# A change to a kernel

A Trainium2 kernel in Tile for eight cores. Each change is traced through the code before it is run; then its result is given, and at the end why.

## The inputs

From the reference program:

~~~python
kernel_name = 'mk_macaron_d1_jaxref_r8_3621d6'
_drawn_inputs = setup_float32
def setup_float32(seed: int=0):
    np.random.seed(seed)
    _w = jnp.asarray
    def _L0_attn_setup():
        import jax, jax.numpy as jnp
        import numpy as np
        B, N, DE, H, DH = (2, 128, 128, 16, 64)
        DK = H * DH
        MIN_EXP = -30.0
        EPS = 0.0001
        key = jax.random.key(0)
        ks = jax.random.split(key, 8)
        def g(i, shape, sc=1.0):
            return jax.random.normal(ks[i], shape, jnp.float32) * sc
        freqs = 10000.0 ** (-np.arange(DH // 2, dtype=np.float64) / (DH // 2))
        omega = jnp.asarray(np.tile(freqs[None, :], (H, 1)), jnp.float32)
        return {'x': g(0, (B, N, DE)), 'Wq': g(1, (DE, 2 * DK), 1.0 / np.sqrt(DE)), 'Wk': g(2, (DE, 2 * DK), 1.0 / np.sqrt(DE)), 'Wv': g(3, (DE, 2 * DK), 1.0 / np.sqrt(DE)), 'Wo': g(4, (2 * DK, DE), 1.0 / np.sqrt(2 * DK)), 'omega': omega, 'mu_raw': g(5, (H,)) - 2.0, 'sigma_raw': g(6, (H,)), 'eta_raw': jnp.ones((H,), jnp.float32), 'gamma_raw': jnp.ones((H,), jnp.float32), 'tau': jnp.ones((H,), jnp.float32), 'nu_raw': jnp.ones((H,), jnp.float32) * 4.0}
    _L0_attn_in = _L0_attn_setup()
    def _L0_ffn_setup():
        import jax, jax.numpy as jnp
        import numpy as np
        B, S, D = (4, 256, 128)
        E, K = (8, 2)
        H = 176
        key = jax.random.key(0)
        kx, kr, k1, k2, k3 = jax.random.split(key, 5)
        s = 0.02
        return {'x': jax.random.normal(kx, (B, S, D), dtype=jnp.float32), 'w_router': jax.random.normal(kr, (E, D), dtype=jnp.float32) * s, 'w1': jax.random.normal(k1, (E, D, H), dtype=jnp.float32) * s, 'w2': jax.random.normal(k2, (E, H, D), dtype=jnp.float32) * s, 'w3': jax.random.normal(k3, (E, D, H), dtype=jnp.float32) * s}
    _L0_ffn_in = _L0_ffn_setup()
    _d = {'L0_attn_x': _L0_attn_in['x'], 'L0_attn_Wq': _L0_attn_in['Wq'], 'L0_attn_Wk': _L0_attn_in['Wk'], 'L0_attn_Wv': _L0_attn_in['Wv'], 'L0_attn_Wo': _L0_attn_in['Wo'], 'L0_attn_omega': _L0_attn_in['omega'], 'L0_attn_mu_raw': _L0_attn_in['mu_raw'], 'L0_attn_sigma_raw': _L0_attn_in['sigma_raw'], 'L0_attn_eta_raw': _L0_attn_in['eta_raw'], 'L0_attn_gamma_raw': _L0_attn_in['gamma_raw'], 'L0_attn_tau': _L0_attn_in['tau'], 'L0_attn_nu_raw': _L0_attn_in['nu_raw'], 'L0_ffn_w_router': _L0_ffn_in['w_router'], 'L0_ffn_w1': _L0_ffn_in['w1'], 'L0_ffn_w2': _L0_ffn_in['w2'], 'L0_ffn_w3': _L0_ffn_in['w3']}
    _x0 = _d['L0_attn_x']
    _d['L0_attn_x'] = jax.random.normal(jax.random.fold_in(jax.random.key(0), 1), (8, 512, 128), dtype=_x0.dtype)
    del _x0
    return _d
def setup_float32(seed=0):
    import zlib
    import numpy as np
    out = dict(_drawn_inputs(seed))
    spreads = {'L0_attn_eta_raw': (1.0, 0.6),
     'L0_attn_gamma_raw': (1.0, 0.6),
     'L0_attn_tau': (1.0, 0.2),
     'L0_attn_nu_raw': (4.0, 0.6)}
    factors = {'L0_ffn_w_router': 8.0, 'L0_ffn_w1': 8.0, 'L0_ffn_w2': 8.0, 'L0_ffn_w3': 8.0}
    for name, (base, spread) in spreads.items():
        noise = np.random.default_rng([zlib.crc32(name.encode()), seed]).standard_normal(out[name].shape)
        drawn = base * np.exp(spread * noise) if base else spread * noise
        out[name] = jnp.asarray(drawn.astype(out[name].dtype))
    for name, factor in factors.items():
        out[name] = (out[name] * factor).astype(out[name].dtype)
    return out
def setup_inputs():
    return {k: jnp.asarray(v).astype(jnp.bfloat16) for k, v in setup_float32(0).items()}
~~~

## The kernel

This version passes the check below.

~~~python
import math
import concourse.bass as bass
import concourse.tile as tile
from concourse import mybir
A = mybir.ActivationFunctionType
O = mybir.AluOpType
F32, BF, F32R, I32 = mybir.dt.float32, mybir.dt.bfloat16, mybir.dt.float32r, mybir.dt.int32
GROUPS = [list(range(8))]
C8 = ("core_a", "core_b", "hbm")
NG = 4
MAGIC = 12582912.0
TWO_PI = 2.0 * math.pi
PI_HI = 6.28125
PI_LO = TWO_PI - PI_HI
def input_shard_spec():
    spec = {"L0_attn_x": (None, C8, None), "L0_attn_omega": (C8, None)}
    for n in ("mu_raw", "sigma_raw", "eta_raw", "gamma_raw", "tau", "nu_raw"):
        spec["L0_attn_" + n] = (C8,)
    return spec
def kernel(tc, ins, outs):
    nc = tc.nc
    V, S, P, T = nc.vector, nc.scalar, nc.gpsimd, nc.tensor
    out = outs[0]
    x = ins["L0_attn_x"]
    from contextlib import ExitStack
    EN = mybir.EngineType
    ACT, PE_, DVE_, POOL_ = EN.Activation, EN.PE, EN.DVE, EN.Pool
    with ExitStack() as es:
        es.enter_context(tc.manual_schedule(engines={ACT, PE_, DVE_, POOL_}))
        cst = es.enter_context(tc.tile_pool(name="cst", bufs=1))
        wk = es.enter_context(tc.tile_pool(name="wk", bufs=2))
        wk1 = es.enter_context(tc.tile_pool(name="wk1", bufs=1))
        wk3 = es.enter_context(tc.tile_pool(name="wk3", bufs=3))
        px = es.enter_context(tc.tile_pool(name="px", bufs=3, space=bass.MemoryType.PSUM))
        pt = es.enter_context(tc.tile_pool(name="pt", bufs=2, space=bass.MemoryType.PSUM))
        pm = es.enter_context(tc.tile_pool(name="pm", bufs=2, space=bass.MemoryType.PSUM))
        py = es.enter_context(tc.tile_pool(name="py", bufs=1, space=bass.MemoryType.PSUM))
        def mmt(shape, dtype=F32):
            return pm.tile(shape, dtype, name="mm", tag="mm")
        xb = cst.tile([128, NG, 128], BF, name="xb")
        w1 = cst.tile([128, 8, 176], BF, name="w1")
        w3 = cst.tile([128, 8, 176], BF, name="w3")
        w2 = cst.tile([128, 11, 128], BF, name="w2")
        prm = cst.tile([128, 6, 2], BF, name="prm")
        omrow = cst.tile([1, 2, 2, 32], BF, name="omrow")
        wr_b = cst.tile([8, 128], BF, name="wr_b")
        wq = cst.tile([128, 2, 128], BF, name="wq")
        wkk = cst.tile([128, 2, 128], BF, name="wkk")
        wv = cst.tile([128, 2, 128], BF, name="wv")
        wo = cst.tile([128, 2, 128], BF, name="wo")
        nc.sync.dma_start(out=xb[:], in_=x[:, :, :].rearrange("(g b) f d -> g (b f) d", g=NG).rearrange("g p d -> p g d"))
        nc.scalar.dma_start(out=wr_b[:], in_=ins["L0_ffn_w_router"][:, :])
        names = ("mu_raw", "sigma_raw", "eta_raw", "gamma_raw", "nu_raw", "tau")
        def load_param(eng, k):
            eng.dma_start(out=prm[:, k, :], in_=ins["L0_attn_" + names[k]][:].unsqueeze(0).to_broadcast([128, 2]))
        nc.sync.dma_start(out=w1[:], in_=ins["L0_ffn_w1"][:, :, :].rearrange("e d h -> d e h"))
        nc.scalar.dma_start(out=w3[:], in_=ins["L0_ffn_w3"][:, :, :].rearrange("e d h -> d e h"))
        om_d = ins["L0_attn_omega"]
        nc.sync.dma_start(out=omrow[:], in_=om_d[:, :].unsqueeze(0).unsqueeze(2).to_broadcast([1, 2, 2, 32]))
        load_param(nc.sync, 5)
        nc.sync.dma_start(out=w2[:], in_=ins["L0_ffn_w2"][:, :, :].rearrange("e h d -> (e h) d").rearrange("(c p) d -> p c d", p=128))
        pid = nc.sync.partition_id()
        for t, n in ((wq, "Wq"), (wkk, "Wk"), (wv, "Wv")):
            nc.sync.dma_start(out=t[:], in_=ins["L0_attn_" + n][:, :].rearrange("d (c k) -> d c k", c=2)[:, :, bass.ds(pid * 128, 128)])
        nc.sync.dma_start(out=wo[:], in_=ins["L0_attn_Wo"][:, :].rearrange("(c k) d -> k c d", c=2)[bass.ds(pid * 128, 128), :, :])
        S.preload_act_table_set("natural_log_exp_and_others")
        identf = cst.tile([128, 128], F32, name="identf")
        identb = cst.tile([128, 128], BF, name="identb")
        load_param(nc.gpsimd, 0)
        load_param(nc.gpsimd, 1)
        P.memset(identf[:], 0.0)
        P.affine_select(out=identf[:], in_=identf[:], pattern=[[-1, 128]], compare_op=O.not_equal, fill=1.0, base=0, channel_multiplier=1)
        for k in range(2, 5):
            load_param(nc.gpsimd, k)
        iot = wk.tile([128, 512], I32, name="iot", tag="L")
        sgn = cst.tile([128, 1], F32, name="sgn")
        V.memset(sgn[:], 1.0)
        for h in range(2):
            V.memset(sgn[64 * h + 32 : 64 * h + 64, :], -1.0)
        io = wk.tile([128, 2, 512], I32, name="io", tag="L")
        sel = cst.tile([128, 2, 2], BF, name="sel")
        V.memset(sel[:], 0.0)
        for h in range(2):
            V.memset(sel[64 * h : 64 * h + 64, 0, h : h + 1], 1.0)
            V.memset(sel[64 * h : 64 * h + 64, 1, h : h + 1], 0.25)
        mhalf = cst.tile([128, 1], F32, name="mhalf")
        V.memset(mhalf[:], -0.5)
        ebase = cst.tile([128, 1], F32, name="ebase")
        V.memset(ebase[:], math.e)
        halfpi = cst.tile([128, 1], F32, name="halfpi")
        V.memset(halfpi[:], math.pi / 2)
        onesb = cst.tile([128, 128], BF, name="onesb")
        V.memset(onesb[:], 1.0)
        cen = cst.tile([128, 128], BF, name="cen")
        V.tensor_copy(identb[:], identf[:])
        V.tensor_scalar(cen[:], identf[:], -1.0 / 128.0, None, O.add)
        AX = mybir.AxisListType.X
        def layernorm(srcs, dsts):
            n = len(srcs)
            st = wk.tile([128, 4, 6], F32, name="ln_st")
            mv = wk.tile([128, 4, 2], F32, name="ln_mv")
            rs = wk.tile([128, 4], F32, name="ln_rs")
            for k in range(n):
                V.bn_stats(out=st[:, k, :], in_=srcs[k])
            for k in range(n):
                V.bn_aggr(out=mv[:, k, :], in_=st[:, k, :])
            V.tensor_scalar(rs[:, 0:n], mv[:, 0:n, 1], 1e-5, None, O.add)
            yield
            P.tensor_tensor(out=rs[:, 0:n], in0=rs[:, 0:n], in1=mhalf[:].to_broadcast([128, n]), op=O.pow)
            yield
            for k in range(n):
                V.tensor_scalar(dsts[k], srcs[k], mv[:, k, 0:1], rs[:, k : k + 1], O.subtract, O.mult)
            yield
        def ffn_route(srcs, xTb, gt, pool_exp):
            n = len(srcs)
            xn = wk1.tile([128, 4, 128], F32, name="f_xn")
            yield from layernorm(srcs, [xn[:, k, :] for k in range(n)])
            pT = mmt([128, n, 128])
            for k in range(n):
                T.transpose(pT[:, k, :], xn[:, k, :], identf[:])
            xTf = wk1.tile([128, 4, 128], F32, name="f_xTf")
            yield
            V.tensor_copy(xTf[:, 0:n, :], pT[:])
            if pool_exp:
                V.tensor_copy(xTb, xTf[:, 0:n, :])
            else:
                S.copy(xTb, pT[:])
            yield
            pl = mmt([128, n, 8])
            for k in range(n):
                T.matmul(pl[:, k, :], xTf[:, k, :], wrT[:])
            lg = wk.tile([128, 4, 8], F32, name="f_lg")[:, 0:n, :]
            V.tensor_copy(lg, pl[:])
            yield
            top = wk.tile([128, 4, 8], F32, name="f_top")
            for k in range(n):
                V.max(top[:, k, :], lg[:, k, :])
            ex = wk.tile([128, 4, 8], F32, name="f_ex")[:, 0:n, :]
            df = wk.tile([128, 4, 8], F32, name="f_df")[:, 0:n, :]
            sm = wk.tile([128, 4], F32, name="f_sm")[:, 0:n]
            V.tensor_tensor(out=df, in0=lg, in1=top[:, 0:n, 0:1].to_broadcast([128, n, 8]), op=O.subtract)
            if pool_exp:
                P.tensor_tensor(out=ex, in0=ebase[:].unsqueeze(2).to_broadcast([128, n, 8]), in1=df, op=O.pow)
            else:
                S.activation(ex, df, A.Exp)
            V.tensor_tensor(out=gt, in0=lg, in1=top[:, 0:n, 1:2].to_broadcast([128, n, 8]), op=O.is_ge)
            yield
            V.reduce_sum(out=sm, in_=ex, axis=AX)
            V.tensor_tensor(out=gt, in0=gt, in1=ex, op=O.mult)
            V.reciprocal(sm, sm)
            V.tensor_scalar(sm, sm, 0.5, None, O.mult)
            V.tensor_tensor(out=gt, in0=gt, in1=sm.unsqueeze(2).to_broadcast([128, n, 8]), op=O.mult)
            yield
        TSETS = ((0, 2), (2, 5), (5, 8), (8, 11))
        def ffn_experts(n, xTb, gt, wa, wb, finish, po, first=True, scl=None, lag=3):
            hg = wk.tile([128, 4, 1408], BF, name="f_hg", tag="DG")
            late1, late2 = [], []
            def tr(k, c):
                lo, hi = TSETS[c]
                ph = mmt([128, hi - lo, 128], BF)
                for j in range(lo, hi):
                    T.transpose(ph[:, j - lo, :], hg[:, k, 128 * j : 128 * j + 128], identb[:])
                hT = wk3.tile([128, 3, 128], BF, name="f_hT", bufs=5)
                if (scl is None and (k + c) % 4 != 3) or (scl is not None and (k < n - 1 or c == 0)):
                    S.copy(hT[:, 0 : hi - lo, :], ph[:])
                else:
                    V.tensor_copy(hT[:, 0 : hi - lo, :], ph[:])
                late2.append((k, c, hT))
            def w2mm(k, c, hT):
                lo, hi = TSETS[c]
                for j in range(lo, hi):
                    T.matmul(po[:, k, :], hT[:, j - lo, :], w2[:, j, :], start=(first and k == 0 and j == 0), stop=(k == n - 1 and j == 10), skip_group_check=True)
                if c == 3:
                    finish(k, po[:, k, :])
            def pgate(c, k):
                pg = pt.tile([128, 352], F32, name="pg", tag="pp")
                T.matmul(pg[:], xTb[:, k, :], wa[:, 2 * c : 2 * c + 2, :].rearrange("p e h -> p (e h)"))
                sg = wk3.tile([128, 352], F32, name="f_sg")
                S.activation(sg[:], pg[:], A.Silu, scale=1.0 if scl is None else scl[:, k : k + 1])
                return sg
            items = [(c, k) for c in range(4) for k in range(n)] if scl is None else [(c, k) for k in range(n) for c in range(4)]
            nxt = pgate(*items[0])
            for i, (c, k) in enumerate(items):
                if True:
                    sg = nxt
                    if i + 1 < len(items):
                        nxt = pgate(*items[i + 1])
                    pu = px.tile([128, 352], F32, name="pu", tag="xp")
                    T.matmul(pu[:], xTb[:, k, :], wb[:, 2 * c : 2 * c + 2, :].rearrange("p e h -> p (e h)"))
                    for e in range(2):
                        V.scalar_tensor_tensor(
                            out=hg[:, k, 352 * c + 176 * e : 352 * c + 176 * e + 176],
                            in0=pu[:, 176 * e : 176 * e + 176],
                            scalar=gt[:, k, 2 * c + e : 2 * c + e + 1],
                            in1=sg[:, 176 * e : 176 * e + 176],
                            op0=O.mult,
                            op1=O.mult,
                        )
                    late1.append((k, c))
                    if len(late1) > lag:
                        tr(*late1.pop(0))
                    if late2 and late2[0][1] == 0 and k < n - 1 and scl is not None and len(late2) < 4:
                        pass
                    else:
                        while len(late2) > 2:
                            w2mm(*late2.pop(0))
                    yield
            while late1:
                tr(*late1.pop(0))
                if len(late2) > 1:
                    w2mm(*late2.pop(0))
                yield
            while late2:
                w2mm(*late2.pop(0))
            yield
        def run(gen):
            for _ in gen:
                pass
        def exchange(dst, src, **pat):
            with tc.collective(replica_groups=GROUPS, shared_outs=[dst], sems=1) as cc:
                inc = cc.remote_dma_broadcast_einops(dst, src, remote_sem=cc.sems[0], **pat)
                cc.wait_inc(cc.sems[0], inc, acquire=[dst])
        dtf = cst.tile([128, 2, 512], F32, name="dtf")
        xTb1 = cst.tile([128, NG, 128], F32R, name="xTb1")
        gt1 = cst.tile([128, NG, 8], F32, name="gt1")
        x1 = cst.tile([128, NG, 128], F32, name="x1")
        wr_ = wk.tile([128, 2, 8, 176], F32R, name="w13r", tag="DG")
        CS = cst.tile([128, 2, 512], BF, name="CS")
        ang = wk1.tile([128, 512], F32, name="ang", tag="M1")
        rn = wk1.tile([128, 512], F32, name="rn", tag="M2")
        mv1 = cst.tile([128, 4, 2], F32, name="mv1")
        rs1 = cst.tile([128, 4], F32, name="rs1")
        st = wk.tile([128, 4, 6], F32, name="ln_st")
        pT = mmt([128, NG, 128], BF)
        for g in range(NG):
            T.transpose(pT[:, g, :], xb[:, g, :], identb[:])
        xTr = wk1.tile([128, NG, 128], BF, name="xTr", tag="SQ")
        S.copy(xTr[:], pT[:])
        ps = mmt([128, 8], BF)
        T.transpose(ps[:], wr_b[:], identb[0:8, 0:8])
        for g in range(NG):
            V.bn_stats(out=st[:, g, :], in_=xb[:, g, :])
        wrT_b = cst.tile([128, 8], BF, name="wrT_b")
        V.tensor_copy(wrT_b[:], ps[:])
        wrT = cst.tile([128, 8], F32, name="wrT")
        for g in range(NG):
            V.bn_aggr(out=mv1[:, g, :], in_=st[:, g, :])
        V.tensor_scalar(rs1[:], mv1[:, :, 1], 1e-5, None, O.add)
        P.tensor_tensor(out=rs1[:], in0=rs1[:], in1=mhalf[:].to_broadcast([128, 4]), op=O.pow)
        P.iota(iot[:], pattern=[[1, 512]], base=0, channel_multiplier=0)
        pc = px.tile([128, 512], F32, name="pc", tag="xp")
        T.matmul(pc[:], cen[:], xTr[:].rearrange("p g t -> p (g t)"))
        pl = pt.tile([128, NG + 1, 8], F32, name="pl", tag="pp")
        T.matmul(pl[:, NG, :], onesb[:], wrT_b[:])
        for g in range(NG):
            T.matmul(pl[:, g, :], xTr[:, g, :], wrT_b[:])
        warm = px.tile([128, 512], F32, name="warm", tag="xp")
        for _ in range(5):
            T.matmul(warm[:], identb[:], xTr[:].rearrange("p g t -> p (g t)"))
        pom = mmt([128, 1])
        T.matmul(pom[:], omrow[:].rearrange("o h s d -> o (h s d)"), onesb[0:1, 0:1])
        em = cst.tile([128, 2], F32, name="em")
        ab = cst.tile([128, 4, 2], F32, name="ab")
        S.copy(xTb1[:].rearrange("p g t -> p (g t)"), pc[:])
        for c in range(4):
            P.tensor_copy(wr_[:, 1, 2 * c : 2 * c + 2], w3[:, 2 * c : 2 * c + 2])
        S.activation(em[:], prm[:, 0, :], A.Exp, scale=-1.0)
        S.copy(wr_[:, 0, 0:2], w1[:, 0:2])
        lg = wk.tile([128, 4, 8], F32, name="f_lg")
        top = wk.tile([128, 4, 8], F32, name="f_top")
        ex = wk.tile([128, 4, 8], F32, name="f_ex")
        df = wk.tile([128, 4, 8], F32, name="f_df")
        sm1 = wk.tile([128, 4], F32, name="f_sm")
        B8 = [128, 4, 8]
        V.tensor_tensor(out=lg[:], in0=mv1[:, :, 0:1].to_broadcast(B8), in1=pl[:, NG : NG + 1, :].to_broadcast(B8), op=O.mult)
        V.tensor_tensor(out=lg[:], in0=pl[:, 0:NG, :], in1=lg[:], op=O.subtract)
        for g in range(NG):
            V.max(top[:, g, :], lg[:, g, :])
        V.tensor_tensor(out=df[:], in0=lg[:], in1=top[:, :, 0:1].to_broadcast(B8), op=O.subtract)
        V.tensor_tensor(out=df[:], in0=df[:], in1=rs1[:].unsqueeze(2).to_broadcast(B8), op=O.mult)
        S.activation(ex[:], df[:], A.Exp)
        S.preload_act_table_set("silu_and_others")
        V.tensor_copy(wr_[:, 0, 2:4], w1[:, 2:4])
        V.tensor_tensor(out=gt1[:], in0=lg[:], in1=top[:, :, 1:2].to_broadcast(B8), op=O.is_ge)
        V.reduce_sum(out=sm1[:], in_=ex[:], axis=AX)
        V.tensor_tensor(out=gt1[:], in0=gt1[:], in1=ex[:], op=O.mult)
        V.reciprocal(sm1[:], sm1[:])
        V.scalar_tensor_tensor(out=sm1[:], in0=sm1[:], scalar=0.5, in1=rs1[:], op0=O.mult, op1=O.mult)
        V.tensor_tensor(out=gt1[:], in0=gt1[:], in1=sm1[:].unsqueeze(2).to_broadcast(B8), op=O.mult)
        V.tensor_copy(wr_[:, 0, 4:6], w1[:, 4:6])
        V.tensor_copy(wr_[:, 0, 6:8], w1[:, 6:8])
        om = cst.tile([128, 1], F32, name="om")
        V.tensor_tensor(out=om[:], in0=pom[:], in1=sgn[:], op=O.mult)
        V.tensor_scalar(ang[:], iot[:], om[:], None, O.mult)
        V.tensor_scalar(rn[:], ang[:], 1.0 / TWO_PI, MAGIC, O.mult, O.add)
        P.iota(io[:, 0, :], pattern=[[-1, 512]], base=384, channel_multiplier=1)
        P.iota(io[:, 1, :], pattern=[[1, 512]], base=0, channel_multiplier=-1)
        P.tensor_copy(wrT[:], wrT_b[:])
        mu = cst.tile([128, 2], F32, name="mu")
        nmu = cst.tile([128, 2], F32, name="nmu")
        sp = cst.tile([128, 4, 2], F32, name="sp")
        mask = cst.tile([128, 128], F32, name="mask")
        P.memset(mask[:], 0.0)
        P.affine_select(out=mask[:], in_=mask[:], pattern=[[-1, 128]], compare_op=O.is_ge, fill=-1e20, base=0, channel_multiplier=1)
        P.tensor_scalar(dtf[:], io[:], 0.0, None, O.max)
        def gathered(k):
            return (xT0[:, k] if k < 2 else xT1[:, k - 2]).rearrange("p r f -> p (r f)")
        xT0 = cst.tile([128, 2, 8, 64], BF, name="xT0")
        xT1 = cst.tile([128, 6, 8, 64], BF, name="xT1")
        st1 = cst.tile([128, 4, 6], F32, name="st1")
        mvs = cst.tile([128, 4, 2], F32, name="mvs")
        rss = cst.tile([128, 4], F32, name="rss")
        def share(g0, g1, dst):
            n = g1 - g0
            for k in range(g0, g1):
                V.bn_aggr(out=mvs[:, k, :], in_=st1[:, k, :])
            V.tensor_scalar(rss[:, g0:g1], mvs[:, g0:g1, 1], 1e-5, None, O.add)
            P.tensor_tensor(out=rss[:, g0:g1], in0=rss[:, g0:g1], in1=mhalf[:].to_broadcast([128, n]), op=O.pow)
            yield
            xn = wk.tile([128, 3, 128], BF, name="a_xn")
            for k in range(n):
                V.tensor_scalar(xn[:, k, :], x1[:, g0 + k, :], mvs[:, g0 + k, 0:1], rss[:, g0 + k : g0 + k + 1], O.subtract, O.mult)
            yield
            pT = mmt([128, n, 128], BF)
            for k in range(n):
                T.transpose(pT[:, k, :], xn[:, k, :], identb[:])
            mine = cst.tile([128, 2 * n, 64], BF, name=f"mine{g0}")
            V.tensor_copy(mine[:].rearrange("p b f -> p (b f)"), pT[:].rearrange("p n t -> p (n t)"))
            exchange(dst[:], mine[:], repeat="R p b f -> S p b R f")
        def finish1(k, po):
            V.tensor_tensor(out=x1[:, k, :], in0=po, in1=xb[:, k, :], op=O.add)
            V.bn_stats(out=st1[:, k, :], in_=x1[:, k, :])
        share0 = share(0, 1, xT0)
        share1 = share(1, 4, xT1)
        e1 = ffn_experts(NG, xTb1, gt1, wr_[:, 0], wr_[:, 1], finish1, py.tile([128, 4, 128], F32, name="po", tag="yp"), scl=rs1)
        rmu = cst.tile([128, 2], F32, name="rmu")
        nA = cst.tile([128, 2], F32, name="nA")
        AB = cst.tile([128, 2], F32, name="AB")
        ncoef = cst.tile([128, 2], F32, name="ncoef")
        cz = cst.tile([128, 2], F32, name="cz")
        rc = cst.tile([128, 2], F32, name="rc")
        rc32 = cst.tile([128, 2], F32, name="rc32")
        nrc = cst.tile([128, 2], F32, name="nrc")
        chain = iter((
            lambda: V.tensor_scalar(em[:], em[:], 1.0, None, O.add),
            lambda: V.reciprocal(mu[:], em[:]),
            lambda: V.tensor_scalar(mu[:], mu[:], 1e-4, None, O.add),
            lambda: V.tensor_scalar(nmu[:], mu[:], -1.0, None, O.mult),
            lambda: V.reciprocal(rmu[:], mu[:]),
            lambda: V.tensor_scalar(rmu[:], rmu[:], -0.5, None, O.mult),
            lambda: V.tensor_scalar(sp[:], prm[:, 1:5, :], 0.0, None, O.max),
        ))
        def step1(n):
            for _ in range(n):
                next(e1)
                next(chain, lambda: None)()
        cls, tmp = {}, {}
        def tables_a(h, j):
            hs = slice(h, h + 1)
            if j == 0:
                cls[h] = wk.tile([128, 2, 512], F32, name="cl", tag=("RO", "cl")[h])
            P.tensor_scalar(cls[h][:, j, :], dtf[:, j, :], nmu[:, hs], -30.0, O.mult, O.max)
        step1(2)
        V.tensor_scalar(rn[:], rn[:], -MAGIC, None, O.add)
        step1(2)
        V.scalar_tensor_tensor(out=ang[:], in0=rn[:], scalar=-PI_HI, in1=ang[:], op0=O.mult, op1=O.add)
        step1(1)
        tables_a(0, 0)
        step1(1)
        V.scalar_tensor_tensor(out=ang[:], in0=rn[:], scalar=-PI_LO, in1=ang[:], op0=O.mult, op1=O.add)
        step1(2)
        V.tensor_scalar(ang[:], ang[:], 3.1415925, -3.1415925, O.min, O.max)
        step1(1)
        next(share0)
        tables_a(0, 1)
        tables_a(1, 0)
        tables_a(1, 1)
        step1(1)
        next(share0)
        step1(2)
        run(share0)
        M = cst.tile([128, 256], BF, name="M")
        wvT = cst.tile([128, 2, 128], BF, name="wvT")
        S.activation(CS[:, 1, :], ang[:], A.Sin)
        step1(1)
        psv = mmt([128, 256], BF)
        for c in range(2):
            T.transpose(psv[:, 128 * c : 128 * c + 128], wv[:, c, :], identb[:])
        V.tensor_copy(wvT[:].rearrange("p c d -> p (c d)"), psv[:])
        S.activation(ang[:], ang[:], A.Abs)
        step1(1)
        for h in range(2):
            r = slice(64 * h, 64 * h + 64)
            psM = mmt([128, 128])
            for c in range(2):
                T.matmul(psM[:], wvT[r, c, :], wo[r, c, :], start=(c == 0), stop=(c == 1))
            V.tensor_copy(M[:, 128 * h : 128 * h + 128], psM[:])
            if h == 0:
                S.activation(CS[:, 0, :], ang[:], A.Sin, scale=-1.0, bias=halfpi[:])
            step1(1)
        EK = cst.tile([128, 2, 512], F32R, name="EK")
        EI = cst.tile([128, 2, 512], F32R, name="EI")
        RT = cst.tile([128, 2, 512], F32, name="RT")
        RA = cst.tile([128, 2, 512], F32, name="RA")
        TT = cst.tile([128, 2, 512], F32, name="TT")
        def tables_e(h):
            cl = cls[h]
            S.activation(EK[:, h, :], cl[:, 1, :], A.Exp)
            S.activation(EI[:, h, :], cl[:, 0, :], A.Exp, scale=-1.0)
        def tables_c(h):
            hs = slice(h, h + 1)
            cl = cls[h]
            e2 = wk.tile([128, 512], F32, name="e2", tag="G")
            S.activation(e2[:], cl[:, 0, :], A.Exp, scale=2.0)
            lv = wk.tile([128, 512], F32, name="lv", tag="L")
            S.activation(lv[:], e2[:], A.Ln, scale=nA[:, hs], bias=AB[:, hs])
            P.tensor_tensor(out=e2[:], in0=cl[:, 0, :], in1=lv[:], op=O.subtract)
            tmp[h] = (e2, lv)
        def tables_b(h):
            hs = slice(h, h + 1)
            e2, lv = tmp[h]
            S.activation(RT[:, h, :], e2[:], A.Exp, bias=nlnu[:, hs])
            P.tensor_copy(RA[:, h, 0:128], RT[:, h, 384:512])
            P.tensor_copy(RA[:, h, 128:512], RT[:, h, 128:512])
        def tables_d(h):
            hs = slice(h, h + 1)
            e2, lv = tmp[h]
            V.tensor_scalar(TT[:, h, :], lv[:], rc32[:, hs], None, O.mult)
            V.scalar_tensor_tensor(out=TT[:, h, 384:512], in0=mask[:], scalar=nrc[:, hs], in1=TT[:, h, 384:512], op0=O.mult, op1=O.add)
        S.activation(ab[:], prm[:, 1:5, :], A.Abs)
        S.preload_act_table_set("natural_log_exp_and_others")
        nlnu = cst.tile([128, 2], F32, name="nlnu")
        OFF = [0, 1024, 128, 512]
        NU = 16
        B = {}
        U = {}
        f4 = "p c j t -> p (c j) t"
        class Batch:
            pass
        def proj(b, k):
            if k == 0:
                B[b] = Batch()
                B[b].QK = wk.tile([128, 2, 2, 512], BF, name="QK")
                B[b].p = [None] * 4
            xt = gathered(b)
            j, c = divmod(k, 2)
            B[b].p[k] = mmt([128, 512])
            T.matmul(B[b].p[k][:], (wq, wkk)[j][:, c, :], xt)
        def proj_e(b, k):
            j, c = divmod(k, 2)
            S.activation(B[b].QK[:, c, j, :], B[b].p[k][:], A.Copy, scale=(1.0, -2.0)[j])
        def vproj(b, half):
            if half == 0:
                B[b].Vp = wk3.tile([128, 4, 256], BF, name="Vp", bufs=4)
                B[b].pv = [None, None]
            xt = gathered(b)
            p1 = mmt([128, 512])
            for k in range(2):
                J = 2 * half + k
                T.matmul(p1[:, 256 * k : 256 * k + 256], xt[:, 128 * J : 128 * J + 128], M[:])
            B[b].pv[half] = p1
        def vproj_e(b, half):
            S.copy(B[b].Vp[:, 2 * half : 2 * half + 2, :].rearrange("p j m -> p (j m)"), B[b].pv[half][:])
        def squares(b, k):
            if k == 0:
                B[b].SQ = wk1.tile([128, 2, 2, 512], BF, name="SQ")
            j, c = divmod(k, 2)
            P.tensor_tensor(out=B[b].SQ[:, c, j, :], in0=B[b].QK[:, c, j, :], in1=B[b].QK[:, c, j, :], op=O.mult)
        def norms(b):
            B[b].pn = mmt([128, 2, 4, 2])
            for j in range(2):
                for I in range(4):
                    for c in range(2):
                        T.matmul(B[b].pn[:, j, I, :], B[b].SQ[:, c, j, 128 * I : 128 * I + 128], sel[:, j, :], start=(c == 0), stop=(c == 1))
        def norms_e(b):
            B[b].nrm = wk.tile([128, 2, 4, 2], F32, name="nrm")
            V.tensor_copy(B[b].nrm[:], B[b].pn[:])
        def diag(b, h, j):
            if h == 0 and j == 0:
                B[b].DG = wk.tile([128, 2, 2, 4, 128], F32R, name="DG")
            P.tensor_tensor(
                out=B[b].DG[:, h, j, :, :],
                in0=identf[:].unsqueeze(1).to_broadcast([128, 4, 128]),
                in1=B[b].nrm[:, j, :, h].unsqueeze(2).to_broadcast([128, 4, 128]),
                op=O.mult,
            )
        def rope_mul(b, k):
            m = wk1.tile([128, 2, 2, 512], BF, name=f"M{k + 1}")
            if k == 0:
                B[b].m = []
            B[b].m.append(m)
            V.tensor_tensor(out=m[:].rearrange(f4), in0=B[b].QK[:].rearrange(f4), in1=CS[:, k, :].unsqueeze(1).to_broadcast([128, 4, 512]), op=O.mult)
        def rope_add(b, k):
            if k == 0:
                B[b].RO = wk.tile([128, 2, 2, 512], BF, name="RO")
                V.tensor_tensor(out=B[b].RO[:, 0], in0=B[b].m[0][:, 0], in1=B[b].m[1][:, 1], op=O.subtract)
            else:
                V.tensor_tensor(out=B[b].RO[:, 1], in0=B[b].m[0][:, 1], in1=B[b].m[1][:, 0], op=O.add)
        ROWS = (((0, 2), 0), ((3,), 512), ((1,), 1024))
        def scores(u, between=None):
            b, h = divmod(u, 2)
            RO, DG = B[b].RO, B[b].DG
            hp = slice(64 * h, 64 * h + 64)
            U[u] = Batch()
            U[u].bk = []
            for rows, o0 in ROWS:
                bk = px.tile([128, 512], F32, name="xp", tag="xp")
                w = 0
                for I in rows:
                    n = 128 * (I + 1)
                    X = bk[:, w : w + n]
                    w += n
                    T.matmul(X, DG[:, h, 0, I, :], EI[:, h, 512 - n : 512], start=True, stop=False, skip_group_check=True)
                    for c in range(2):
                        T.matmul(X, RO[hp, c, 0, 128 * I : 128 * I + 128], RO[hp, c, 1, 0:n], start=False, stop=False, skip_group_check=True)
                    for J in range(I + 1):
                        d = I - J
                        T.matmul(X[:, 128 * J : 128 * J + 128], EK[:, h, 128 * d : 128 * d + 128], DG[:, h, 1, J, :], start=False, stop=(J == I), skip_group_check=True)
                U[u].bk.append((bk, w, RA[:, h, :] if len(rows) == 2 else RT[:, h, 512 - w : 512], o0))
                if between is not None and o0 < 1024:
                    between(o0 // 512)
        def maha(u):
            L = U[u].L = wk.tile([128, 1280], F32, name="L")
            for bk, w, tab, o0 in U[u].bk:
                V.scalar_tensor_tensor(out=L[:, o0 : o0 + w], in0=bk[:, 0:w], scalar=0.0, in1=tab, op0=O.max, op1=O.mult)
        def logs(u):
            S.activation(U[u].L[:], U[u].L[:], A.Ln, bias=1.0)
        def logits(u):
            h = u % 2
            L = U[u].L
            U[u].mx = wk.tile([128, 4], F32, name="mx")
            for I in (3, 2, 1, 0):
                n = 128 * (I + 1)
                sl = slice(OFF[I], OFF[I] + n)
                V.tensor_tensor_reduce(out=L[:, sl], in0=L[:, sl], in1=TT[:, h, 512 - n : 512], scale=ncoef[:, h : h + 1], scalar=3.0e38, op0=O.add, op1=O.min, accum_out=U[u].mx[:, I : I + 1])
        def exps(u, rows):
            if rows[0] == 3:
                U[u].Pb = wk.tile([128, 1280], BF, name="Pb")
                U[u].sm = wk.tile([128, 4], F32, name="sm")
            for I in rows:
                n = 128 * (I + 1)
                sl = slice(OFF[I], OFF[I] + n)
                S.activation(U[u].Pb[:, sl], U[u].L[:, sl], A.Exp, bias=U[u].mx[:, I : I + 1], scale=-1.0, accum_out=U[u].sm[:, I : I + 1])
        def recip(u):
            V.reciprocal(U[u].sm[:], U[u].sm[:])
        def diag_r(u):
            U[u].DR = wk.tile([128, 4, 128], BF, name="DR")
            P.tensor_tensor(out=U[u].DR[:], in0=identf[:].unsqueeze(1).to_broadcast([128, 4, 128]), in1=U[u].sm[:].unsqueeze(2).to_broadcast([128, 4, 128]), op=O.mult)
        JS = ((0,), (1, 3), (2,))
        def ptrans(u, k):
            if k == 0:
                U[u].pp, U[u].PT = {}, {}
            pp = U[u].pp[k] = pt.tile([128, 512], F32, name="pp", tag="pp")
            w = 0
            for J in JS[k]:
                for I in range(J, 4):
                    T.matmul(pp[:, w : w + 128], U[u].Pb[:, OFF[I] + 128 * J : OFF[I] + 128 * J + 128], U[u].DR[:, I, :])
                    w += 128
        def ptrans_e(u, k):
            PT = U[u].PT[k] = wk3.tile([128, 512], BF, name="PT", bufs=4)
            w = sum(512 - 128 * J for J in JS[k])
            if k == 2:
                V.tensor_copy(PT[:, 0:w], U[u].pp[k][:, 0:w])
            else:
                S.copy(PT[:, 0:w], U[u].pp[k][:, 0:w])
        def values(u, k):
            b, h = divmod(u, 2)
            if h == 0 and k == 0:
                B[b].yp = py.tile([128, 512], F32, name="yp", tag="yp")
            w = 0
            for J in JS[k]:
                n = 512 - 128 * J
                T.matmul(B[b].yp[:, 128 * J : 512], B[b].Vp[:, J, 128 * h : 128 * h + 128], U[u].PT[k][:, w : w + n], start=(h == 0 and J == 0), stop=(h == 1 and J == 2), skip_group_check=True)
                w += n
        ysrc = {}
        yrcv = [cst.tile([128, 8, 2, 64], BF, name=f"yrcv{g}") for g in range(NG)]
        def y_out(b):
            g, bb = divmod(b, 2)
            if bb == 0:
                ysrc[g] = wk.tile([128, 2, 8, 64], BF, name="ysrc")
            V.tensor_copy(ysrc[g][:, bb, :, :].rearrange("p r f -> p (r f)"), B[b].yp[:])
            if bb == 1:
                exchange(yrcv[g][:], ysrc[g][:], rearrange="R p b S f -> S p R b f")
        x2 = cst.tile([128, NG, 128], F32, name="x2")
        xTb2 = cst.tile([128, NG, 128], BF, name="xTb2")
        gt2 = cst.tile([128, NG, 8], F32, name="gt2")
        ob = cst.tile([128, NG, 128], BF, name="ob")
        def route2(g0, g1, pool_exp):
            for g in range(g0, g1):
                pr = mmt([128, 128])
                for r in range(8):
                    T.matmul(pr[:], yrcv[g][:, r].rearrange("p b f -> p (b f)"), identb[:], start=(r == 0), stop=(r == 7))
                V.tensor_tensor(out=x2[:, g, :], in0=pr[:], in1=x1[:, g, :], op=O.add)
            yield
            yield from ffn_route([x2[:, g, :] for g in range(g0, g1)], xTb2[:, g0:g1, :], gt2[:, g0:g1, :], pool_exp)
        def experts2(g0, g1):
            n = g1 - g0
            og = cst.tile([128, n, 8, 128], BF, name=f"og{g0}")
            def fin(k, po):
                g = g0 + k
                V.tensor_tensor(out=ob[:, g, :], in0=po, in1=x2[:, g, :], op=O.add)
                if k < n - 1:
                    return
                exchange(og[:], ob[:, g0:g1, :], repeat="R p g f -> S p g R f")
                for j in range(n):
                    for bb in range(2):
                        eng = nc.sync if n > 1 or bb == 0 else nc.scalar
                        eng.dma_start(out=out[2 * (g0 + j) + bb, :, :].rearrange("(r f) d -> f r d", f=64), in_=og[64 * bb : 64 * bb + 64, j, :, :])
            yield from ffn_experts(g1 - g0, xTb2[:, g0:g1, :], gt2[:, g0:g1, :], w1, w3, fin, po2[:, g0:g1, :], g0 == 0)
        def filler(n):
            f = pt.tile([128, 512], F32, name="fill", tag="pp")
            for _ in range(n):
                T.matmul(f[:], identb[:], w1[:, 0:3, :].rearrange("p e h -> p (e h)")[:, 0:512])
        def squares_v(b, k):
            if k == 0 and b > 0:
                B[b].SQ = wk1.tile([128, 2, 2, 512], BF, name="SQ")
            j, c = divmod(k, 2)
            V.tensor_tensor(out=B[b].SQ[:, c, j, :], in0=B[b].QK[:, c, j, :], in1=B[b].QK[:, c, j, :], op=O.mult)
        B[0] = Batch()
        B[0].QK = wk.tile([128, 2, 2, 512], BF, name="QK")
        B[0].SQ = wk1.tile([128, 2, 2, 512], BF, name="SQ")
        B[0].p = [px.tile([128, 512], F32, name="p0", tag="xp") if k < 3 else pt.tile([128, 512], F32, name="p0", tag="pp") for k in range(4)]
        for k in range(4):
            T.matmul(B[0].p[k][:], (wq, wkk)[k // 2][:, k % 2, :], gathered(0))
        for k in range(4):
            proj_e(0, k)
        for k in range(2, 4):
            S.activation(B[0].SQ[:, k % 2, 1, :], B[0].p[k][:], A.Square, scale=-2.0)
        S.activation(ab[:], ab[:], A.Exp, scale=-1.0)
        S.activation(ab[:], ab[:], A.Ln, bias=1.0)
        step1(3)
        squares_v(0, 0)
        squares_v(0, 1)
        run(e1)
        next(share1)
        P.tensor_tensor(out=sp[:], in0=sp[:], in1=ab[:], op=O.add)
        P.tensor_tensor(out=nA[:], in0=sp[:, 0, :], in1=rmu[:], op=O.mult)
        P.tensor_tensor(out=AB[:], in0=sp[:, 1, :], in1=sp[:, 2, :], op=O.add)
        P.tensor_tensor(out=AB[:], in0=AB[:], in1=nA[:], op=O.subtract)
        P.tensor_scalar(ncoef[:], sp[:, 3, :], 64.0, 0.5, O.add, O.mult)
        P.tensor_tensor(out=ncoef[:], in0=ncoef[:], in1=prm[:, 5, :], op=O.mult)
        P.tensor_scalar(cz[:], ncoef[:], 0.0, 1e-12, O.is_equal, O.mult)
        P.tensor_tensor(out=ncoef[:], in0=ncoef[:], in1=cz[:], op=O.add)
        S.activation(nlnu[:], sp[:, 3, :], A.Ln)
        tables_c(0)
        filler(7)
        norms(0)
        filler(7)
        m = B[0].m = [wk1.tile([128, 2, 2, 512], BF, name=f"M{t + 1}") for t in range(2)]
        def rope0(t, j):
            V.tensor_tensor(out=m[t][:, :, j, :], in0=B[0].QK[:, :, j, :], in1=CS[:, t, :].unsqueeze(1).to_broadcast([128, 2, 512]), op=O.mult)
        tables_e(0)
        rope0(0, 0)
        rope0(1, 0)
        V.tensor_scalar(nlnu[:], nlnu[:], -1.0, None, O.mult)
        rope0(0, 1)
        norms_e(0)
        diag(0, 0, 0)
        diag(0, 0, 1)
        rope0(1, 1)
        for k in range(2):
            proj(1, k)
            proj_e(1, k)
        tables_b(0)
        rope_add(0, 0)
        rope_add(0, 1)
        next(share1)
        V.reciprocal(rc[:], ncoef[:])
        V.tensor_scalar(rc32[:], rc[:], 32.0, None, O.mult)
        V.tensor_scalar(nrc[:], rc[:], -1.0, None, O.mult)
        filler(4)
        def between0(i):
            if i == 0:
                run(share1)
            else:
                proj(1, 2)
                proj(1, 3)
        diag(0, 1, 0)
        diag(0, 1, 1)
        tables_e(1)
        scores(0, between0)
        proj_e(1, 2)
        proj_e(1, 3)
        tables_c(1)
        tables_d(0)
        squares_v(1, 0)
        squares_v(1, 1)
        maha(0)
        squares_v(1, 2)
        squares_v(1, 3)
        filler(4)
        norms(1)
        tables_b(1)
        norms_e(1)
        tables_d(1)
        logs(0)
        for half in range(2):
            vproj(0, half)
        filler(5)
        scores(1)
        for half in range(2):
            vproj_e(0, half)
        diag(1, 0, 0)
        diag(1, 0, 1)
        rope_mul(1, 0)
        logits(0)
        exps(0, (3, 2, 1, 0))
        rope_mul(1, 1)
        rope_add(1, 0)
        rope_add(1, 1)
        for k in range(4):
            proj(2, k)
            proj_e(2, k)
        filler(2)
        maha(1)
        logs(1)
        scores(2)
        recip(0)
        diag_r(0)
        diag(1, 1, 0)
        diag(1, 1, 1)
        for k in range(4):
            squares_v(2, k)
        logits(1)
        exps(1, (3, 2, 1, 0))
        ptrans(0, 0)
        ptrans_e(0, 0)
        ptrans(0, 1)
        ptrans_e(0, 1)
        norms(2)
        for half in range(2):
            vproj(2, half)
            vproj_e(2, half)
        filler(2)
        maha(2)
        norms_e(2)
        logs(2)
        scores(3)
        ptrans(0, 2)
        recip(1)
        diag_r(1)
        diag(2, 0, 0)
        diag(2, 0, 1)
        rope_mul(2, 0)
        ptrans_e(0, 2)
        rope_mul(2, 1)
        rope_add(2, 0)
        rope_add(2, 1)
        for k in range(4):
            proj(3, k)
            proj_e(3, k)
        for k in range(3):
            squares(3, k)
        vproj(3, 0)
        vproj_e(3, 0)
        for half in range(2):
            vproj(1, half)
            vproj_e(1, half)
        for k in range(3):
            values(0, k)
        vproj(3, 1)
        bg = None
        def advance(gen, n):
            for _ in range(n):
                if next(gen, "end") == "end":
                    return
        for s in range(3, NU + 2):
            even = s % 2 == 0
            qb = (s + 5) // 2 if not even and (s + 5) // 2 < 8 else None
            vb = s // 2 + 2 if even and s // 2 + 2 < 8 else None
            nb = (s + 3) // 2 if not even and (s + 3) // 2 < 8 else None
            db = (s + 1) // 2 if not even and (s + 1) // 2 < 8 else None
            eb = s // 2 + 1 if even and s // 2 + 1 < 8 else None
            new, mid, old = (s if 0 <= s < NU else None), (s - 1 if 1 <= s <= NU else None), (s - 2 if s >= 2 else None)
            if old is not None:
                ptrans(old, 0)
                ptrans_e(old, 0)
                ptrans(old, 1)
                ptrans_e(old, 1)
            if s == NU + 1:
                advance(bg, 1)
            if not even and s // 2 + 2 < 8:
                vproj_e(s // 2 + 2, 1)
            if even and s // 2 + 2 < 8:
                proj_e(s // 2 + 2, 2)
            if new is not None and s > 0:
                maha(new)
            if even and s >= 4:
                y_out(s // 2 - 2)
            if eb is not None:
                diag(eb, 0, 0)
                diag(eb, 0, 1)
            if vb is not None:
                squares(vb, 0)
                squares(vb, 1)
            if nb is not None:
                squares(nb, 3)
            if db is not None:
                diag(db, 1, 0)
                diag(db, 1, 1)
            if new is not None and 0 < s < NU - 1:
                scores(s + 1)
            if mid is not None and mid > 0:
                logits(mid)
                exps(mid, (3, 2, 1, 0))
            if s == NU:
                advance(bg, 2)
            if old is not None:
                ptrans(old, 2)
            if nb is not None:
                rope_mul(nb, 0)
            if eb is not None:
                rope_add(eb, 0)
            if mid is not None:
                recip(mid)
                diag_r(mid)
            if s == NU:
                advance(bg, 2)
            if vb is not None:
                squares(vb, 2)
            if old is not None:
                ptrans_e(old, 2)
            if new is not None and s > 0:
                logs(new)
            if nb is not None:
                norms(nb)
                norms_e(nb)
                rope_mul(nb, 1)
            if eb is not None:
                rope_add(eb, 1)
            if qb is not None:
                proj(qb, 0)
                proj_e(qb, 0)
                proj(qb, 1)
                proj_e(qb, 1)
            elif not even and s < NU:
                filler(2)
            if even and vb is None and s < NU:
                filler(2)
            if vb is not None:
                proj(vb, 3)
                proj_e(vb, 3)
                vproj(vb, 0)
                vproj_e(vb, 0)
            if old is not None:
                values(old, 0)
                values(old, 1)
                values(old, 2)
            if qb is not None:
                proj(qb, 2)
            if vb is not None:
                vproj(vb, 1)
            if s == NU - 1:
                bg = route2(0, 3, False)
        y_out(7)
        run(bg)
        S.preload_act_table_set("silu_and_others")
        po2 = py.tile([128, 4, 128], F32, name="po", tag="yp")
        e012 = experts2(0, 3)
        advance(e012, 3)
        r3 = route2(3, 4, True)
        for _ in range(9):
            advance(r3, 1)
            advance(e012, 1)
        run(r3)
        e3 = experts2(3, 4)
        for _ in range(4):
            advance(e012, 1)
            advance(e3, 1)
        run(e012)
        run(e3)
~~~

## The check

Each version is built for the chip and then run in the instruction-level simulator with its race detector on. The run must end, and the outputs must be finite and agree with the reference within bounds. A version can fail by a data race, a semaphore race, a deadlock, NaN or inf, wrong values, a read of memory that it has not written, or a refusal by the build. The simulator fills memory that was never written with NaN and refuses most reads of bytes that still belong to an earlier tile. Tile gives a tile its slot at its first write; tiles of one tag take their slots in the order in which the code first writes them, while other ready work may be reordered; a deadlock over slots is found when the kernel is built. The race detector takes semaphore waits and drains, with what follows from them, as order. Queue order serves between TensorE's matmuls and transposes, except in the row-tile case below; on another engine it does not order a compute instruction's write after an earlier compute instruction's read, whatever the distance. It also counts as data races, when nothing orders them, two engines on one PSUM bank and 32-partition quadrant, reads included; two matmuls from different row tiles of one tiling mode into one bank and quadrant; and two Pool instructions in which different Q7 cores both read or both write the same 16 partitions, the cores being counted from each operand's start partition. A wait on an engine's compute instruction covers its earlier compute instructions. Most reads of SBUF or PSUM bytes last written under another tensor's name are refused, padding included.

## Change 1, to the kernel above

~~~diff
--- before.py
+++ after.py
@@ -324,6 +324,7 @@
             pT = mmt([128, n, 128], BF)
             for k in range(n):
                 T.transpose(pT[:, k, :], xn[:, k, :], identb[:])
+            yield
             mine = cst.tile([128, 2 * n, 64], BF, name=f"mine{g0}")
             V.tensor_copy(mine[:].rearrange("p b f -> p (b f)"), pT[:].rearrange("p n t -> p (n t)"))
             exchange(dst[:], mine[:], repeat="R p b f -> S p b R f")
@@ -412,10 +413,12 @@
             cl = cls[h]
             e2 = wk.tile([128, 512], F32, name="e2", tag="G")
             S.activation(e2[:], cl[:, 0, :], A.Exp, scale=2.0)
-            lv = wk.tile([128, 512], F32, name="lv", tag="L")
+            lv = wk.tile([128, 512], F32, name="lv")
             S.activation(lv[:], e2[:], A.Ln, scale=nA[:, hs], bias=AB[:, hs])
-            P.tensor_tensor(out=e2[:], in0=cl[:, 0, :], in1=lv[:], op=O.subtract)
             tmp[h] = (e2, lv)
+        def tables_s(h):
+            e2, lv = tmp[h]
+            P.tensor_tensor(out=e2[:], in0=cls[h][:, 0, :], in1=lv[:], op=O.subtract)
         def tables_b(h):
             hs = slice(h, h + 1)
             e2, lv = tmp[h]
@@ -652,12 +655,13 @@
         tables_e(0)
         rope0(0, 0)
         rope0(1, 0)
-        V.tensor_scalar(nlnu[:], nlnu[:], -1.0, None, O.mult)
-        rope0(0, 1)
         norms_e(0)
         diag(0, 0, 0)
         diag(0, 0, 1)
+        tables_s(0)
+        rope0(0, 1)
         rope0(1, 1)
+        V.tensor_scalar(nlnu[:], nlnu[:], -1.0, None, O.mult)
         for k in range(2):
             proj(1, k)
             proj_e(1, k)
@@ -671,7 +675,7 @@
         filler(4)
         def between0(i):
             if i == 0:
-                run(share1)
+                next(share1)
             else:
                 proj(1, 2)
                 proj(1, 3)
@@ -679,85 +683,98 @@
         diag(0, 1, 1)
         tables_e(1)
         scores(0, between0)
+        tables_c(1)
+        tables_s(1)
         proj_e(1, 2)
         proj_e(1, 3)
-        tables_c(1)
+        tables_b(1)
         tables_d(0)
         squares_v(1, 0)
         squares_v(1, 1)
+        run(share1)
         maha(0)
         squares_v(1, 2)
         squares_v(1, 3)
-        filler(4)
-        norms(1)
-        tables_b(1)
-        norms_e(1)
-        tables_d(1)
         logs(0)
-        for half in range(2):
-            vproj(0, half)
-        filler(5)
-        scores(1)
+        filler(3)
+        def between1(i):
+            if i == 0:
+                norms(1)
+            else:
+                vproj(0, 0)
+        scores(1, between1)
+        vproj(0, 1)
         for half in range(2):
             vproj_e(0, half)
+        rope_mul(1, 0)
+        norms_e(1)
         diag(1, 0, 0)
         diag(1, 0, 1)
-        rope_mul(1, 0)
-        logits(0)
-        exps(0, (3, 2, 1, 0))
         rope_mul(1, 1)
         rope_add(1, 0)
         rope_add(1, 1)
+        diag(1, 1, 0)
+        diag(1, 1, 1)
+        maha(1)
         for k in range(4):
             proj(2, k)
             proj_e(2, k)
-        filler(2)
-        maha(1)
         logs(1)
-        scores(2)
+        def between2(i):
+            vproj(2, i)
+        scores(2, between2)
+        logits(0)
+        exps(0, (3, 2, 1, 0))
+        tables_d(1)
+        for k in range(2):
+            squares(2, k)
+        for k in range(2, 4):
+            squares_v(2, k)
         recip(0)
         diag_r(0)
-        diag(1, 1, 0)
-        diag(1, 1, 1)
-        for k in range(4):
-            squares_v(2, k)
-        logits(1)
-        exps(1, (3, 2, 1, 0))
-        ptrans(0, 0)
-        ptrans_e(0, 0)
-        ptrans(0, 1)
-        ptrans_e(0, 1)
+        for half in range(2):
+            vproj_e(2, half)
         norms(2)
-        for half in range(2):
-            vproj(2, half)
-            vproj_e(2, half)
-        filler(2)
         maha(2)
         norms_e(2)
         logs(2)
-        scores(3)
-        ptrans(0, 2)
-        recip(1)
-        diag_r(1)
+        ptrans(0, 0)
+        ptrans(0, 1)
+        for k in range(2):
+            proj(3, k)
+        def between3(i):
+            if i == 0:
+                ptrans(0, 2)
+            else:
+                proj(3, 2)
+                proj(3, 3)
         diag(2, 0, 0)
         diag(2, 0, 1)
+        scores(3, between3)
+        ptrans_e(0, 0)
+        ptrans_e(0, 1)
+        logits(1)
+        for k in range(2):
+            proj_e(3, k)
+        exps(1, (3, 2, 1, 0))
+        for k in range(2, 4):
+            proj_e(3, k)
         rope_mul(2, 0)
         ptrans_e(0, 2)
         rope_mul(2, 1)
+        recip(1)
+        diag_r(1)
         rope_add(2, 0)
         rope_add(2, 1)
-        for k in range(4):
-            proj(3, k)
-            proj_e(3, k)
         for k in range(3):
             squares(3, k)
+        for k in range(3):
+            values(0, k)
         vproj(3, 0)
         vproj_e(3, 0)
         for half in range(2):
             vproj(1, half)
             vproj_e(1, half)
-        for k in range(3):
-            values(0, k)
         vproj(3, 1)
         bg = None
         def advance(gen, n):
~~~

### Trace

**1. The diff in order.**
- `share`: a new `yield` falls between the transposes into `pT` (tag `mm`) and the `mine` copy.
- `tables_c`: `lv` leaves tag `L` for its own tag `lv` (two slots of 2048 bytes). The Pool subtract becomes `tables_s`.
- Batch 0: `norms_e(0)`, the diags and `tables_s(0)` come before `rope0(0,1)`. The `nlnu` negation follows `rope0(1,1)`.
- `between0(0)`: `next(share1)` replaces `run(share1)`, and `run(share1)` now precedes `maha(0)`.
- From `scores(0)` to `values(0,k)`: reordered, with `between1/2/3` putting `norms`, `vproj`, `ptrans` and `proj` inside `scores`. `filler` calls shrink, and two of batch 2's squares go to Pool.

**2. Generator counts.** Does a `next` run off the end or leave work undone? `share` now has three yields: after `rss`, after `xn`, after the transposes. share0 gets `next, next, run`, and the run finishes it. share1 gets `next` after `run(e1)`, `next` after `rope_add(0,1)`, `next` in `between0(0)` (reaching the third yield), then `run`. No StopIteration arises. `scores` calls `between(o0 // 512)` with 0 and 1 only.

**3. Space.** Per partition: cst about 76,480 bytes, wk 2 x 40,000 with the new tag, wk1 16,384, wk3 20,352. The sum is 193,216, against about 208 KiB. It fits by over 19 KiB.

**4. The `mm` tag, two slots, first part.** Order of first writes: norms(0)=a, proj(1,0)=b, proj(1,1)=c, share1 `pT`=d, proj(1,2)=e, proj(1,3)=f.
- c has its slot at the latest when a is read by `norms_e(0)`, earlier on DVE; d when `proj_e(1,0)`, and e when `proj_e(1,1)`, both earlier on ACT, have run.
- f needs d or e read: d by the `mine` copy, which the code writes after `scores(0)`, or e by `proj_e(1,2)` on ACT. Is that a cycle? TensorE stops at proj(1,3) with the third bank of `scores(0)` unwritten. DVE before the copy has `tables_d(0)` (lv, rc32, nrc, mask) and `squares_v(1,0)`, `squares_v(1,1)`, reading QK written by `proj_e(1,0)` and `proj_e(1,1)`. None wants a later matmul. `maha(0)`, which does need the third bank, stands after `run(share1)`. The copy runs, f gets its slot, and `scores(0)` ends.

**5. ACT and Pool around that stall.** ACT runs `tables_e(1)`, `tables_c(1)`, then `proj_e(1,2)` and `proj_e(1,3)`, which waits for f, then `tables_b(1)`. Pool runs `tables_s(1)`, then the RA copies behind `tables_b(1)`, then whatever the exchange puts there. The `mine` copy needs nothing from Pool after `rss`. The chain goes DVE, PE, ACT, Pool, one way. The engine on which `cc.wait_inc` sits is not printed.

**6. tables_s and nlnu.** `tables_s(0)` overwrites e2, which Ln on ACT reads first; Tile tracks that read and write. `tables_b(0)` follows it in the text and reads the result. The negation of `nlnu` also precedes `tables_b(0)`. `cls[0]` shares tag `RO`: RO of batch 1 takes its slot at `rope_add(1,0)`, after `tables_s(0)`, its last reader. The two `lv` tiles have a slot each, so `tables_d(1)` may come late. It precedes `logits(1)`, which reads TT[:,1].

**7. `mm`, second part.** norms(1)=g after `proj_e(1,2)`; vproj(0,0)=h after `proj_e(1,3)`; vproj(0,1)=i at the latest after `norms_e(1)`.
- norms(1) sits inside `scores(1)` and needs `squares_v(1,3)`, which on DVE follows `maha(0)`, not `maha(1)`. `norms_e(1)` comes after `rope_mul(1,0)`, which needs only QK and CS, and before `maha(1)`.
- proj(2,0..3) take the slots of h, i and then their own, each with its `proj_e` before the reuse. xT1 is exchanged by then.
- vproj(2,0) and vproj(2,1) inside `scores(2)` need `proj_e(2,2)` and `proj_e(2,3)`, already written. norms(2) needs `vproj_e(2,0)`, behind `exps(0)`, which waits for `logits(0)`; on DVE that follows `maha(1)`. None of these waits on norms(2).
- proj(3,0) needs at most `vproj_e(2,1)`; proj(3,1) needs at most `norms_e(2)`, which follows `maha(2)`. `maha(2)` needs all of `scores(2)`, earlier on TensorE.

**8. Inside scores(3).** `ptrans(0,2)` is the third `pp` tile in a row, so it needs `ptrans_e(0,0)`. On ACT that comes directly after `logs(2)`, and `logs(2)` needs only `maha(2)`. proj(3,2) needs `proj_e(3,0)`, proj(3,3) needs `proj_e(3,1)`; on ACT both stand before `exps(1)`, and what precedes them does not need scores(3). Could `ptrans_e(0,2)` on DVE hold something up? It follows `logits(1)` and `rope_mul(2,0)`, and its matmuls precede proj(3,2) on TensorE. It is satisfied.

**9. Other tags.**
- `L`: iot, io, L0, L1, then L2 at `maha(2)` in L0's slot. Its last reader `exps(0)` depends on `logits(0)`, before `maha(2)` on DVE. L3 is written in the loop after `exps(1)`.
- `xp`: scores(n+1) waits for `maha(n)`, always ahead on DVE.
- `SQ`, one slot: `squares(2,0)` on Pool waits for norms(1); `squares(3,0)` for norms(2). Each earlier norms is already on TensorE.
- `DG`: batch 2 takes batch 0's slot after scores(1); scores(3) reads batch 1.
- `QK`: batch 3 takes batch 1's slot after `rope_mul(1,1)`. `RO`: batch 2 takes batch 0's after scores(1).
- `Vp` first writes stay 0, 2, 3, 1.

**10. Legality and races.** The moved Pool work, `tables_s` and `squares(2,0..1)` among it, reads and writes SBUF only, from partition 0, so core ranges agree. Pool and DVE write disjoint quarters of SQ. The Trainium skill's PSUM page makes two engines in one bank and quadrant a collision; every interposed matmul writes its own bank-padded tile, and within each `bk` the matmul order is unchanged.

**11. Values and loop entry.** `values(0,k)` now precedes the vproj of batches 3 and 1. It reads Vp0 and three PT tiles already written, and writes yp, whose old `po` was read by `finish1`. At s=3 the loop finds `vproj_e(3,1)`, scores(3), `diag_r(1)` and squares 0..2 of batch 3 in place.

**12. Weighing.** No cycle, unwritten read or changed arithmetic was found. The riskiest place is proj(1,3) waiting in `scores(0)` for the `mine` copy or `proj_e(1,2)`; with `run(share1)` before `maha(0)` neither needs the third bank. The remaining doubt lies in unseen exchange placement. The forecast is a pass.

Verdict before the run: it passes the check (chance of passing: 86 in 100).

### Result

The version passed the check.

## Why change 1 passed

A near version deadlocked:

~~~text
concourse.bass_interp.DeadlockException: Deadlock detected!
Tile L_874 (needed by I-875, InstTensorScalarPtr from kernel.py::528) is waiting for a slot of tag 'L' (without tag= or offset=, a tile's tag is its name) of pool 'wk' (bufs=2); all of that tag's slots are held by L_798, lv_779.
Tile xp_892 (needed by I-893, InstMatmult from kernel.py::516) is waiting for a slot of tag 'xp' (without tag= or offset=, a tile's tag is its name) of pool 'px' (bufs=3); all of that tag's slots are held by xp_809, xp_837, xp_849.
If the tiles on a line above must be live at the same time, raise bufs= for their tag or give some of them another tag.
[cut]
~~~

From that version to this one:

~~~diff
--- before.py
+++ after.py
@@ -414,5 +414,5 @@
             e2 = wk.tile([128, 512], F32, name="e2", tag="G")
             S.activation(e2[:], cl[:, 0, :], A.Exp, scale=2.0)
-            lv = wk.tile([128, 512], F32, name="lv", tag="L")
+            lv = wk.tile([128, 512], F32, name="lv")
             S.activation(lv[:], e2[:], A.Ln, scale=nA[:, hs], bias=AB[:, hs])
             tmp[h] = (e2, lv)
~~~

The riskiest move is `tables_d(1)`, which now comes after `logits(0)` and so after `maha(1)`. It reads `lv` of head 1, so that tile stays live across `maha(1)`. `lv = wk.tile([128, 512], F32, name="lv")` gives the two `lv` tiles a tag of their own with two slots. In tag `L`, batch tiles of units 0 and 1 then take the slots of `iot` and `io`. Unit 2's tile takes unit 0's slot after `exps(0)`.

The near version differs only by `tag="L"`. There `L_874`, the tile for `maha(1)`, finds both slots held by `L_798` and `lv_779`. `lv_779` is released by `tables_d(1)`, and `L_798` only after `logits(0)` and `exps(0)`. Both `logits(0)` and `tables_d(1)` stand behind `maha(1)` on VectorE, so nothing frees a slot. `xp_892`, likely the first bank of `scores(2)`, waits in turn because `maha(1)` never reads `scores(1)`'s banks.

Before the change the shared tag was safe: `tables_d(1)` stood before `scores(1)` and `maha(1)`. That tag `L` has two slots, both held at `maha(1)`, comes from the code's `bufs=2` and the message.

On a chip. No chip run of this version is shown, and a pass in the simulator leaves that open.

The trace in hindsight. Step 6 decided it: each `lv` has a slot, "so tables_d(1) may come late"; step 9's `L` sequence completes it.

Step 5, "The mine copy needs nothing from Pool after `rss`", is false in queue order: `V.reciprocal(rc[:], ncoef[:])` stands ahead of the copy on VectorE and needs Pool's `ncoef` work, issued after `rss`. That work precedes the stall, so the conclusion holds.

Step 11, "the loop finds `vproj_e(3,1)`" in place, is false: only `vproj(3, 1)` precedes the loop, which issues `vproj_e` itself at s=3.

The space total recounts to 193,216. Step 5 left the engine of `cc.wait_inc` open: by default it executes nothing and holds no engine. The pass settles that doubt for the checker. Step 12 ranked the `proj(1,3)` wait first, though the near failure lay in `lv`.

To carry over. When a reordering under `manual_schedule` moves the last reader of a tile past the first write of a later tile of the same tag, count that tag's live tiles against `bufs` and see whether the releasing reads stand behind the waiting write on the same engine, or wait for it or for work behind it.
